# A change to a kernel

A Trainium2 kernel in raw Bass. Each change is traced through the code before it is run; then its result is given, and at the end why.

## The inputs

From the reference program:

~~~python
kernel_name = 'mk_xattn_ffn_d1_seqx_r8_3a9cbd'
~~~

The reference program's inputs, by name, type and shape:

~~~text
x: float32 [16, 64, 512]
ctx_4096: float32 [16, 64, 512]
L0_xattn_Wq: float32 [512, 4096]
L0_xattn_Wk: float32 [512, 1024]
L0_xattn_Wv: float32 [512, 1024]
L0_xattn_Wo: float32 [4096, 512]
L0_xattn_q_norm_w: float32 [128]
L0_xattn_k_norm_w: float32 [128]
L0_ffn_w_gate: float32 [1376, 512]
L0_ffn_w_up: float32 [1376, 512]
L0_ffn_w_down: float32 [512, 1376]
~~~

## The kernel

This version passes the check below. Parts that the changes do not touch are left out, as marked.

~~~python
from contextlib import ExitStack
import numpy as np
import concourse.bass as bass
from concourse import mybir
P = 128
TOK, HID = 1024, 512
TILES = TOK // P
KC = HID // P
GROUPS, HPG, HD = 8, 4, 128
NQ = 64
FF = 1376
FFC = -(-FF // P)
FFL = FF - (FFC - 1) * P
UNITS = GROUPS * TILES
LEAD = 6
ORDER = [(0, t) for t in range(LEAD)]
for i in range(TILES - LEAD):
    ORDER += [(1, i), (0, LEAD + i)]
ORDER += [(1, t) for t in range(TILES - LEAD, TILES)] + [(g, t) for g in range(2, GROUPS) for t in range(TILES)]
FIRST = [ORDER.index((g, 0)) for g in range(GROUPS)]
OPENING = ORDER.index((0, TILES - 1)) + 1
# ... lines 22 to 28 left out
NP = len(PIECES)
PARTS = (((0, 2), (2, 5), (5, 8)), ((0, 5), (5, 8))) + (((0, 8),),) * (GROUPS - 2)
MATS = (((0, 2), (2, 3), (3, 4)), ((0, 3), (3, 4))) + (((0, 4),),) * (GROUPS - 2)
CHAINS = [(g, part) for g in range(GROUPS) for part in range(len(PARTS[g]))]
# ... lines 33 to 38 left out
CTX_UNITS = (2, 4)
K_EPS = [(0, 0, 1), (0, 1, 2), (0, 2, 4), (0, 4, 6), (1, 0, 6), (0, 6, 8), (1, 6, 8)] + [(g, 0, TILES) for g in range(2, GROUPS)]
O_INV = [(0, 0, 4), (0, 4, 6), (0, 6, 8)] + [(g, 0, TILES) for g in range(1, GROUPS)]
A_FIRST = OPENING
# ... lines 43 to 58 left out
TOP, LAT = 2.0 ** 14, 2.0 ** 10
V_DROP = 2.0 ** -13
NORM_MIN = 1e-20
# ... lines 62 to 69 left out
def tile_at(n):
    return ORDER[n][1] if n < UNITS and ORDER[n][0] == 0 else None
# ... lines 72 to 74 left out
def stats_in(n):
# ... lines 76 to 79 left out
    return [(g, i) for i in {0: (0, 1), 1: (2, 3), 2: (4, 5), 3: (6, 7)}.get(j, ()) if g < GROUPS]
def splits_in(n):
# ... lines 82 to 87 left out
    return now + [(g, i) for i in {5: (0, 1), 6: (2, 3), 7: (4, 5)}.get(j, ()) if g < GROUPS]
def chain_in(n):
    g, j = n // TILES + 1, n % TILES
    if n < TILES:
        return {1: (0, 2), 3: (1, 0), 6: (1, 1)}.get(n)
    return (g, 0) if g < GROUPS and j == 4 else None
def chain_no(g, part):
    return CHAINS.index((g, part))
# ... lines 96 to 99 left out
def build(nc, x, ctx_t, w_attn, norm_w, w_ffn, out):
    es = ExitStack()
    with es:
        def sb(name, shape, dt, stack=es):
            return stack.enter_context(nc.sbuf_tensor(name, shape, dt))
        def sem(name):
            return es.enter_context(nc.semaphore(name))
# ... lines 107 to 111 left out
        ones_bf = sb("ones_bf", [P, P], BF16)
# ... lines 113 to 150 left out
        w_sum = sb("w_sum", [P, NP], BF16)
        w_norm = sb("w_norm", [P, 4], F32)
# ... lines 153 to 180 left out
        qt = sb("qt", [P, 2, 2 * HPG, NQ], F16)
        prob = sb("prob", [P, 4, P], F32)
        norm_row, wprod = prob[:, 0:2, :], prob[:, 2, :]
        ps = sb("ps", [P, 2, 4 * P], F16)
        pt = sb("pt", [P, 2, 2, 4, P], F16)
        ot = sb("ot", [P, 2, HPG * P], F16)
        sq_junk = sb("sq_junk", [P, 2 + HPG, HD], BF16)
        k_ss = sb("k_ss", [P, 2], F32)
        k_v = sb("k_v", [P, 2], F32)
        k_r = sb("k_r", [P, 2], F32)
        q_ss = sb("q_ss", [P, HPG], F32)
        q_v = sb("q_v", [P, HPG], F32)
        q_r = sb("q_r", [P, HPG], F32)
        s_max = sb("s_max", [P, 4], F32)
        s_neg = sb("s_neg", [P, 4], F32)
        p_sum = sb("p_sum", [P, 4], F32)
        p_inv = sb("p_inv", [P, 4], F32)
        def bank(name):
            return es.enter_context(nc.psum_tensor(name, [P, 512], F32))
        b_kv, b_q, b_s, b_pt, b_ot, b_o = (bank(f"b_{x}") for x in ("kv", "q", "s", "pt", "ot", "o"))
        b_up = es.enter_context(nc.psum_tensor("b_up", [P, 2, 512], F32))
        b_kvs, b_qs = (b_up[:, 1, :], b_kv), (b_pt, b_q)
        b_fsum = b_up[:, 0, TILES + 4:TILES + 7]
# ... lines 204 to 210 stand in the diff
            return [sem(f"{name}{i}") for i in range(count)]
        lat_in = sems("lat_in0 lat_in1")
        x_in, ctx_in = row_of_sems("x_in", TILES), row_of_sems("ctx_in", TILES)
        w0_in, w_in, abs_in = row_of_sems("w0_in", NP), row_of_sems("w_in", NP), row_of_sems("abs_in", 2)
        tern_in = sems("tern_in0 tern_in1")
        out_done = sems("out_done0 out_done1")
        norm_in, id_zero, id_done, id_bf_done, ones_done, half_done = sems(
            "norm_in id_zero id_done id_bf_done ones_done half_done")
        nw_step, nw_done, mask_zero, mask_done = sems("nw_step nw_done mask_zero mask_done")
        stats_done, aggr_done, var_done, neg_mean_done, rstd_done, ln_done, xn_done = sems(
            "stats_done aggr_done var_done neg_mean_done rstd_done ln_done xn_done")
        lat_hi_done, lat_lo_done, ctx_hi_done, ctx_lo_done, w_hi_done, w_lo_done = sems(
            "lat_hi_done lat_lo_done ctx_hi_done ctx_lo_done w_hi_done w_lo_done")
        w_sq_done, w_sum_done, w_stat_mm, w_norm_done, w_half_done, w_s_done, w_inv_done, k_eps_done, o_inv_done, q_eps_done = sems(
            "w_sq_done w_sum_done w_stat_mm w_norm_done w_half_done w_s_done w_inv_done k_eps_done o_inv_done q_eps_done")
        c_sq_done, c_sum_done, c_stat_mm, c_norm_done, c_half_done, c_s_done, row_s_done, row_si_done, row_sq_done, least_done, v_s_done, m_inv_done = sems(
            "c_sq_done c_sum_done c_stat_mm c_norm_done c_half_done c_s_done row_s_done row_si_done row_sq_done least_done v_s_done m_inv_done")
        kv_mm, pv_mm, s_mm, q_mm, o_mm = sems("kv_mm pv_mm s_mm q_mm o_mm")
        k_sq_done, k_sum_done, k_r_done, kn_done = sems("k_sq_done k_sum_done k_r_done kn_done")
        q_sq_done, q_sum_done, q_r_done, qn_done = sems("q_sq_done q_sum_done q_r_done qn_done")
        ks_hi_done, ks_lo_done, qs_hi_done, qs_lo_done, v_hi_done, v_lo_done = sems(
            "ks_hi_done ks_lo_done qs_hi_done qs_lo_done v_hi_done v_lo_done")
        ps_hi_done, ps_lo_done, ot_hi_done, ot_lo_done = sems("ps_hi_done ps_lo_done ot_hi_done ot_lo_done")
# ... lines 234 to 286 left out
        def _(sp):
# ... lines 288 to 344 left out
            for n in range(UNITS):
                if n >= 3:
                    turn_p(n - 3)
                if n >= 1:
                    turn_q(n - 1)
                    for g, i in splits_in(n - 1):
                        if 0 < g < GROUPS - 1:
# ... lines 352 to 364 left out
                if tile_at(n + 2) is not None:
                    turn_lat(tile_at(n + 2))
# ... lines 367 to 379 left out
            def turn_h(t):
                if t in H_ON_DVE:
                    sp.wait_ge(h_int_done, H_ON_DVE.index(t) + 1)
# ... lines 383 to 398 left out
        def _(pool):
# ... lines 400 to 408 left out
            def ln_power(t, i):
                pool.wait_ge(aggr_done, t + 1)
                pool.tensor_scalar(ln_r[:, i, 0:1], ln_mv[:, i, 1:2], LN_EPS, LAT ** -2, ALU.add, ALU.mult).then_inc(var_done, 1)
# ... lines 412 to 416 left out
            def rows_of(c):
                a, b = CTX_SETS[c]
                pool.wait_ge(c_s_done, c + 1)
                pool.tensor_scalar(least[:, a:b], c_s[:, a:b], V_DROP, V_DROP * LAT, ALU.mult, ALU.min).then_inc(least_done, 1)
                pool.wait_ge(row_s_done, b)
                pool.tensor_tensor(row_sq[:, a:b, :], row_s[:, a:b, :], row_s[:, a:b, :], ALU.mult).then_inc(row_sq_done, 1)
                pool.wait_ge(row_si_done, c + 1)
                pool.wait_ge(least_done, c + 1)
                pool.tensor_tensor(v_s[:, a:b, :], row_si[:, a:b, :],
                                   least[:, a:b].rearrange("p (t o) -> p t o", o=1).to_broadcast([P, b - a, 2]),
                                   ALU.mult).then_inc(v_s_done, 1)
            def x_power(t, i):
                pool.wait_ge(aggr_done, t + (TILES + 1))
                pool.tensor_tensor(ln_r[:, i, 0:1], ln_mv[:, i, 1:2], ln_eps[:, :], ALU.add).then_inc(var_done, 1)
                pool.tensor_tensor(ln_r[:, i, 2:3], ln_mv[:, i, 0:1], minus_one[:, :], ALU.mult).then_inc(neg_mean_done, 1)
# ... lines 432 to 435 left out
                pool.tensor_tensor(ln_r[:, i, 3:4], ln_r[:, i, 2:3], ln_r[:, i, 1:2], ALU.mult).then_inc(ln_done, 1)
            def k_power(n):
                g, t = ORDER[n]
                pool.wait_ge(k_eps_done, step_of(K_EPS, n))
                pool.wait_ge(k_sq_done, n + 1)
                pool.tensor_tensor(k_v[:, :], k_ss[:, :], k_eps[:, g % 2, t, :], ALU.add).then_inc(k_sum_done, 1)
                pool.wait_ge(k_sum_done, n + 1)
                need(pool, kn_done, 2 * n)
                pool.tensor_tensor(k_r[:, :], k_v[:, :], half[:, 0:2], ALU.pow).then_inc(k_r_done, 1)
# ... lines 445 to 452 left out
                pool.tensor_tensor(q_r[:, :], q_v[:, :], half[:, :], ALU.pow).then_inc(q_r_done, 1)
            def low_k(n):
                pool.wait_ge(ks_hi_done, n + 1)
                pool.tensor_tensor(ks[:, 1, :], kn[:, :, :].rearrange("p b d -> p (b d)"), ks[:, 0, :],
                                   ALU.subtract).then_inc(ks_lo_done, 1)
            def low_q(n):
                pool.wait_ge(qs_hi_done, n + 1)
                pool.tensor_tensor(qs[:, 1, :], qn[:, :, :].rearrange("p h d -> p (h d)"), qs[:, 0, :],
                                   ALU.subtract).then_inc(qs_lo_done, 1)
            def low_p(n):
                pool.wait_ge(ps_hi_done, n + 1)
                pool.tensor_tensor(ps[:, 1, :], prob[:, :, :].rearrange("p i k -> p (i k)"), ps[:, 0, :],
                                   ALU.subtract).then_inc(ps_lo_done, 1)
            ln_power(0, 0)
            ln_power(1, 1)
            rows_of(0)
            low_lat(1)
            rows_of(1)
            k_power(0)
            ln_power(2, 0)
            low_k(0)
            q_power(0)
            low_lat(2)
# ... lines 476 to 487 stand in the diff
                if n < UNITS:
                    q_power(n)
                if tile_at(n + 2) is not None:
                    low_lat(tile_at(n + 2))
                if tile_at(n + 3) is not None:
                    ln_power(tile_at(n + 3), tile_at(n + 3) % 2)
                if n >= 2:
                    low_p(n - 2)
            def int_h(t, i):
                pool.wait_ge(h_rounded, t + 1)
                if t >= 2:
                    pool.wait_ge(hqt_in[i], 16 * (t // 2))
                pool.tensor_tensor(hq[:, i, 0:FF], hid[:, i, :], magic_col[:, :].to_broadcast([P, FF]), ALU.subtract).then_inc(h_pool_done, 1)
            for t in range(2, 4):
                x_power(t, t % 2)
            for t in range(2, TILES):
                if t + 2 < TILES:
                    x_power(t + 2, t % 2)
                if t < TILES - 1:
                    int_h(t - 1, 1 - t % 2)
        @block.scalar
        def _(act):
            def w_squares(g, i):
                act.wait_ge(w_in[i] if g else w0_in[i], 16 * g if g else 16)
                if g == 1:
                    act.wait_ge(w_sum_done, scaled(0, i))
                elif g:
                    act.wait_ge(w_sum_done, scaled(g - 1, i))
                done = g * NP + i
                need(act, w_sq_done, done - 2)
                width = PIECES[i][1]
                act.activation(w_junk[:, done % 3, 0:width], w_loaded(g, i), ACT.Square,
                               accum_out=w_ss[:, i:i + 1]).then_inc(w_sq_done, 1)
# ... lines 521 to 527 left out
            def split_ctx(t):
                act.wait_ge(c_s_done, ctx_set(t) + 1)
                for dst, src in zip(ctx_rows(False, t), ctx_loaded(t)):
                    act.activation(dst, src, ACT.Copy, scale=c_s[:, t:t + 1]).then_inc(ctx_hi_done, 1)
# ... lines 532 to 546 left out
            def squares_k_high_v(n):
# ... lines 548 to 555 left out
                if tile_at(n) is not None:
# ... lines 557 to 561 left out
            def high_ot(n):
                act.wait_ge(pv_mm, n + 1)
                act.activation(ot[:, 0, :], b_ot[:, :], ACT.Copy, scale=1.0 / TOP).then_inc(ot_hi_done, 1)
# ... lines 565 to 572 left out
                act.wait_ge(q_mm, n + 1)
                need(act, q_sum_done, n)
                for h in range(HPG):
                    i = act.activation(sq_junk[:, 2 + h, :], b_qs[n % 2][:, h * HD:(h + 1) * HD], ACT.Square,
                                       scale=1.0 / LIFT, accum_out=q_ss[:, h:h + 1])
                i.then_inc(q_sq_done, 1)
            w_squares(0, 0)
            w_squares(0, 1)
            c_squares(0)
            w_squares(0, 2)
            split_w(0, 0)
            split_w(0, 1)
            split_ctx(0)
            w_squares(0, 3)
            w_squares(0, 4)
            c_squares(1)
            split_lat(1)
            split_w(0, 2)
            split_w(0, 3)
            split_w(0, 4)
            split_ctx(1)
            squares_k_high_v(0)
            c_squares(2)
            c_squares(3)
# ... lines 597 to 604 stand in the diff
                act.activation(xn[:, i, :], tile_cols(acc, t), ACT.Identity, scale=ln_r[:, i, 1:2],
                               bias=ln_r[:, i, 3:4]).then_inc(xn_done, 1)
            def round_x(t, i):
                act.wait_ge(x_inv_done, t + 1)
                act.activation(xn[:, i, :], xn[:, i, :], ACT.Identity, scale=fq[:, i, X_INV],
                               bias=magic_col[:, :]).then_inc(x_rounded, 1)
            def copy_xqt(t, i):
                act.wait_ge(xqt_mm, t + 1)
                act.activation(xqt[:, i, :, :].rearrange("p k r -> p (k r)"), b_xqt, ACT.Copy).then_inc(xqt_done, 1)
            def silu(t, i, c):
                act.wait_ge(gu_mm, 4 * t + (c + 1))
                if c == 0:
                    act.wait_ge(x_deq_done, t + 1)
                if 4 * t + c >= 2:
                    act.wait_ge(h_done, 4 * t + (c - 1))
                act.activation(gated[:, c % 2, :], pair(t, c)[0][:, 0:GUN], ACT.Silu,
                               scale=fq[:, i, X_DEQ_G]).then_inc(silu_done, 1)
            def round_h(t, i):
                act.wait_ge(h_inv_done, t + 1)
                act.activation(hid[:, i, :], hid[:, i, :], ACT.Identity, scale=fq[:, i, H_INV],
                               bias=magic_col[:, :]).then_inc(h_rounded, 1)
            def last_round_h():
                act.wait_ge(h_inv_done, TILES)
                for chunks in LAST_PARTS:
# ... lines 629 to 631 left out
            def last_copy_hqt():
# ... lines 633 to 638 left out
                act.activation(last[:, b[0] * P:b[-1] * P], b_ot[:, 0:full * P // 2].bitcast(BF16), ACT.Copy)
                act.activation(last[0:FFL, b[-1] * P:FFC * P], b_ot[0:FFL, full * P // 2:(full + 1) * P // 2].bitcast(BF16),
# ... lines 641 to 646 left out
                if t < TILES:
                    silu(t, i, 1)
                    round_h(t - 1, 1 - i)
                    silu(t, i, 2)
                if t + 2 < TILES:
                    x_norm(t + 2, i)
                if t < TILES:
                    silu(t, i, 3)
                if t == TILES:
                    last_round_h()
                    last_copy_hqt()
            def x_work(n):
                for i in range(2):
                    if n == X_FIRST + i + 1:
                        x_norm(i, i)
                    elif n == X_FIRST + i + 3:
                        round_x(i, i)
            def x_work(n):
                for i in range(2):
                    if n == X_FIRST + i + 1:
                        x_norm(i, i)
                    elif n == X_FIRST + i + 3:
                        round_x(i, i)
# ... lines 670 to 678 stand in the diff
                    split_w(g, i)
                squares_q(n)
                if tile_at(n + 2) is not None:
                    split_lat(tile_at(n + 2))
                if n + 1 in CTX_UNITS:
                    for t in range(*CTX_SETS[CTX_UNITS.index(n + 1) + 3]):
                        c_squares(t)
                for g, i in stats_in(n):
                    w_squares(g, i)
            for n in range(OPENING, UNITS):
                high_ot(n - 4)
                for g, i in stats_in(n):
                    w_squares(g, i)
                for g, i in splits_in(n):
                    split_w(g, i)
                squares_k_high_v(n)
                x_work(n)
                exps(n - 2)
                squares_q(n)
                for a in abs_in_unit(n):
                    abs_sums(a)
                for t in turns_of(n):
                    tern(t)
# ... lines 702 to 719 left out
        def _(dve):
            def split_w(g, i):
                dve.wait_ge(w_hi_done, g * NP + i + 1)
                dve.scalar_tensor_tensor(out=w_piece(g, True, i), in0=w_loaded(g, i), scalar=scale_of(i),
                                         in1=w_piece(g, False, i), op0=ALU.mult, op1=ALU.subtract).then_inc(w_lo_done, 1)
            def split_ctx(t):
                dve.wait_ge(ctx_hi_done, 2 * t + 2)
                for dst, src, hi in zip(ctx_rows(True, t), ctx_loaded(t), ctx_rows(False, t)):
                    i = dve.scalar_tensor_tensor(out=dst, in0=src, scalar=c_s[:, t:t + 1], in1=hi,
                                                 op0=ALU.mult, op1=ALU.subtract)
                i.then_inc(ctx_lo_done, 1)
            def ln_stats(t, i, src):
                dve.bn_stats(ln_stat[:, i, :], src).then_inc(stats_done, 1)
                dve.wait_ge(stats_done, t + 1)
                dve.tensor_copy(wait_carrier[:, :], ones[:, 0:1])
                dve.bn_aggr(ln_mv[:, i, :], ln_stat[:, i, :]).then_inc(aggr_done, 1)
            def lat_stats(t):
                dve.wait_ge(x_in[t], 16)
                ln_stats(t, t % 2, acc[:, t * HID:(t + 1) * HID])
            def norm_lat(t):
                dve.wait_ge(ln_done, t + 1)
                need(dve, lat_lo_done, t - 1)
                dve.tensor_scalar(xn[:, t % 2, :], acc[:, t * HID:(t + 1) * HID], ln_mv[:, t % 2, 0:1], ln_r[:, t % 2, 1:2],
                                  ALU.subtract, ALU.mult).then_inc(xn_done, 1)
            def w_sums(g, part):
                a, b = pieces_of(g, part)
                dve.wait_ge(w_sq_done, g * NP + b)
                need(dve, w_stat_mm, chain_no(g, part))
                dve.tensor_copy(w_sum[:, a:b], w_ss[:, a:b]).then_inc(w_sum_done, 1)
# ... lines 749 to 755 stand in the diff
                dve.tensor_scalar(w_half[:, a:b], w_norm[:, a:b].bitcast(I32), 1, EXPONENT,
                                  ALU.logical_shift_right, ALU.bitwise_and).then_inc(w_half_done, 1)
                dve.wait_ge(w_half_done, chain_no(g, part) + 1)
                dve.tensor_scalar(w_s[:, a:b].bitcast(I32), w_half[:, a:b], -1, SQRT_BITS,
                                  ALU.mult, ALU.add).then_inc(w_s_done, 1)
            def w_epsilons(g, part):
                a, b = mats(g, part)
                dve.wait_ge(w_s_done, chain_no(g, part) + 1)
                dve.tensor_scalar(w_se[:, g % 2, a:b], w_s[:, a:b], EPS_ROOT, None, ALU.mult).then_inc(w_inv_done, 1)
                dve.reciprocal(w_si[:, g % 2, a:b], w_s[:, a:b]).then_inc(w_inv_done, 1)
                dve.wait_ge(w_inv_done, 2 * chain_no(g, part) + 2)
            def q_epsilons(g):
                dve.tensor_scalar(q_eps[:, g % 2, :], lat_sq[:, :], w_se[:, g % 2, MAT_Q:MAT_Q + 1], w_se[:, g % 2, MAT_Q:MAT_Q + 1],
                                  ALU.mult, ALU.mult).then_inc(q_eps_done, 1)
            def k_epsilons(g, a, b):
                dve.tensor_scalar(k_eps[:, g % 2, a:b, :], row_sq[:, a:b, :], w_se[:, g % 2, MAT_K:MAT_K + 1], w_se[:, g % 2, MAT_K:MAT_K + 1],
                                  ALU.mult, ALU.mult).then_inc(k_eps_done, 1)
            def o_scales(g, a, b):
                dve.tensor_scalar(o_inv[:, g % 2, a:b], m_inv[:, a:b], w_si[:, g % 2, MAT_V:MAT_V + 1], w_si[:, g % 2, MAT_O:MAT_O + 1],
                                  ALU.mult, ALU.mult).then_inc(o_inv_done, 1)
            def c_sums(c):
                a, b = CTX_SETS[c]
                dve.wait_ge(c_sq_done, b)
                dve.tensor_copy(c_sum[:, a:b], c_ss[:, a:b]).then_inc(c_sum_done, 1)
            def c_norms(c):
                a, b = CTX_SETS[c]
                dve.wait_ge(c_stat_mm, c + 1)
                dve.tensor_scalar(c_norm[:, a:b], b_cstat[:, a:b], 2.0 * TOP ** -2, NORM_MIN, ALU.mult, ALU.max).then_inc(c_norm_done, 1)
            def c_scales(c):
                a, b = CTX_SETS[c]
                dve.wait_ge(c_norm_done, c + 1)
                dve.tensor_scalar(c_half[:, a:b], c_norm[:, a:b].bitcast(I32), 1, EXPONENT,
                                  ALU.logical_shift_right, ALU.bitwise_and).then_inc(c_half_done, 1)
                dve.wait_ge(c_half_done, c + 1)
                dve.tensor_scalar(c_s[:, a:b].bitcast(I32), c_half[:, a:b], -1, SQRT_BITS,
                                  ALU.mult, ALU.add).then_inc(c_s_done, 1)
            def c_rows(c):
# ... lines 793 to 795 left out
                for t in range(a, b):
                    dve.scalar_tensor_tensor(out=row_s[:, t, :], in0=of_ctx[:, :], scalar=c_s[:, t:t + 1], in1=of_lat[:, :],
                                             op0=ALU.mult, op1=ALU.add).then_inc(row_s_done, 1)
# ... lines 799 to 804 left out
            def norm_q(n):
                dve.wait_ge(q_r_done, n + 1)
                need(dve, qs_lo_done, n)
                dve.tensor_tensor(qn[:, :, :], b_qs[n % 2][:, :].rearrange("p (h d) -> p h d", h=HPG),
                                  q_r[:, :].rearrange("p (h o) -> p h o", o=1).to_broadcast([P, HPG, HD]),
                                  ALU.mult).then_inc(qn_done, 1)
# ... lines 811 to 813 left out
            def row_max(n):
# ... lines 815 to 817 left out
                dve.tensor_scalar(s_neg[:, :], s_max[:, :], s_scale, -1.0, ALU.mult, ALU.mult).then_inc(neg_done, 1)
            def norm_k(n):
# ... lines 820 to 822 left out
                for b in range(2):
                    dve.scalar_tensor_tensor(out=kn[:, b, :], in0=b_kvs[n % 2][:, 2 * b * HD:(2 * b + 1) * HD],
                                             scalar=k_r[:, b:b + 1], in1=wrow[:, :],
                                             op0=ALU.mult, op1=ALU.mult).then_inc(kn_done, 1)
# ... lines 827 to 830 left out
            def low_v(n):
                t = ORDER[n][1]
                for b in range(2):
                    i = dve.scalar_tensor_tensor(out=v_lo[:, n % 4, b, :], in0=b_kvs[n % 2][:, (2 * b + 1) * HD:(2 * b + 2) * HD],
                                                 scalar=v_s[:, t, b:b + 1], in1=v_hi[:, n % 4, b, :],
                                                 op0=ALU.mult, op1=ALU.subtract)
                i.then_inc(v_lo_done, 1)
            def low_ot(n):
                dve.wait_ge(ot_hi_done, n + 1)
                dve.scalar_tensor_tensor(out=ot[:, 1, :], in0=b_ot[:, :], scalar=1.0 / TOP, in1=ot[:, 0, :],
                                         op0=ALU.mult, op1=ALU.subtract).then_inc(ot_lo_done, 1)
            def normalise(n):
# ... lines 843 to 845 left out
                dve.scalar_tensor_tensor(out=prob[:, :, :], in0=prob[:, :, :], scalar=TOP,
                                         in1=p_inv[:, :].rearrange("p (i o) -> p i o", o=1).to_broadcast([P, 4, P]),
                                         op0=ALU.mult, op1=ALU.mult).then_inc(pn_done, 1)
# ... lines 849 to 852 left out
            def add_out(n):
# ... lines 854 to 856 left out
                dve.scalar_tensor_tensor(out=acc[:, t * HID:(t + 1) * HID], in0=b_o[:, :], scalar=o_inv[:, g % 2, t:t + 1],
                                         in1=acc[:, t * HID:(t + 1) * HID], op0=ALU.mult, op1=ALU.add).then_inc(acc_done, 1)
            dve.memset(magic_col[:, :], MAGIC)
            dve.memset(of_ctx[:, :], 0.0).then_inc(mask_zero, 1)
            dve.memset(of_lat[:, :], 0.0).then_inc(mask_zero, 1)
            dve.memset(ones_bf[:, :], 1.0)
            dve.wait_ge(mask_zero, 2)
            for f in range(2):
                dve.memset(of_ctx[NQ * f:NQ * f + NQ, f:f + 1], 1.0)
                dve.memset(of_lat[NQ * (1 - f):NQ * (1 - f) + NQ, f:f + 1], LAT).then_inc(mask_done, 1)
            dve.memset(ones[:, :], 1.0).then_inc(ones_done, 1)
            lat_stats(0)
            norm_lat(0)
            w_sums(0, 0)
            dve.wait_ge(xn_done, 1)
            dve.tensor_copy(xs[:, 0, 0, :], xn[:, 0, :]).then_inc(lat_hi_done, 1)
            dve.wait_ge(lat_hi_done, 1)
            dve.tensor_tensor(xs[:, 0, 1, :], xn[:, 0, :], xs[:, 0, 0, :], ALU.subtract).then_inc(lat_lo_done, 1)
            w_norms(0, 0)
            w_scales(0, 0)
            c_sums(0)
            w_epsilons(0, 0)
            c_norms(0)
            c_scales(0)
            lat_stats(1)
            split_w(0, 0)
# ... lines 883 to 904 stand in the diff
            dve.wait_ge(nw_step, 3)
            dve.reciprocal(wmax_inv, wmax_g).then_inc(nw_step, 1)
            dve.tensor_scalar(s_scale, wmax_g, HD ** 0.5 / LIFT ** 2, None, ALU.mult).then_inc(nw_step, 1)
            dve.wait_ge(nw_step, 5)
            dve.tensor_scalar(wrow[:, :], wprod, wmax_inv, None, ALU.mult).then_inc(nw_done, 1)
            split_w(0, 4)
            c_rows(1)
            split_ctx(1)
            lat_stats(2)
            c_sums(2)
            dve.wait_ge(nw_done, 1)
            norm_k(0)
            low_v(0)
            dve.wait_ge(row_sq_done, 2)
            k_epsilons(0, 1, 2)
            norm_lat(2)
            c_norms(2)
            c_scales(2)
            lat_stats(3)
            c_rows(2)
            dve.wait_ge(row_sq_done, 3)
            k_epsilons(0, 2, 4)
            def sums():
                dve.wait_ge(abs_done, TURNS)
                dve.tensor_reduce(fsum, asum[:, :].rearrange("p (w c) -> p w c", w=3), AX.X, ALU.add).then_inc(fsum_done, 1)
            def scales():
                dve.wait_ge(fsum_mm, 1)
                dve.tensor_scalar(wsc, b_fsum, 1.0 / (HID * FF), Q_EPS, ALU.mult, ALU.max).then_inc(wsc_done, 1)
# ... lines 933 to 952 left out
            def x_clip(t, i):
                dve.wait_ge(x_max_done, t + 1)
                dve.tensor_scalar(fq[:, i, X_SCALE], fq[:, i, X_MAX], Q_EPS, 1.0 / 127.0, ALU.max, ALU.mult).then_inc(x_clipped, 1)
            def x_scale(t, i):
                dve.wait_ge(x_clipped, t + 1)
                dve.reciprocal(fq[:, i, X_INV], fq[:, i, X_SCALE]).then_inc(x_inv_done, 1)
                dve.tensor_scalar(fq[:, i, X_DEQ], wsc[:, 0:2], fq[:, i, X_SCALE], None, ALU.mult).then_inc(x_deq_done, 1)
# ... lines 960 to 962 left out
            def gate_up(t, i, c):
# ... lines 964 to 966 left out
                dve.scalar_tensor_tensor(out=hid[:, i, c * GUN:(c + 1) * GUN], in0=pair(t, c)[1][:, 0:GUN],
                                         scalar=fq[:, i, X_DEQ_U], in1=gated[:, c % 2, :],
                                         op0=ALU.mult, op1=ALU.mult).then_inc(h_done, 1)
# ... lines 970 to 980 left out
            def h_scale(t, i):
                dve.wait_ge(h_max_done, t + 1)
                dve.tensor_scalar(fq[:, i, H_SCALE], fq[:, i, H_MAX], Q_EPS, 1.0 / 127.0, ALU.max, ALU.mult).then_inc(h_clipped, 1)
                dve.wait_ge(h_clipped, t + 1)
                dve.reciprocal(fq[:, i, H_INV], fq[:, i, H_SCALE]).then_inc(h_inv_done, 1)
                dve.tensor_scalar(fq[:, i, H_DEQS[t // 2 % 2]], fq[:, i, H_SCALE], wsc[:, 2:3], None, ALU.mult).then_inc(h_deq_done, 1)
# ... lines 987 to 994 left out
            def result(t, i):
# ... lines 996 to 999 left out
                dve.scalar_tensor_tensor(out=res[:, i, :], in0=b_o[:, :], scalar=fq[:, i, H_DEQS[t // 2 % 2]], in1=tile_cols(acc, t),
                                         op0=ALU.mult, op1=ALU.add).then_inc(res_done, 1)
# ... lines 1002 to 1036 left out
                if t < TILES:
                    gate_up(t, i, 3)
            def x_work(n):
                for i in range(2):
                    stage = n - X_FIRST - i
                    if stage == 0:
                        x_stats(i, i)
                        x_aggr(i, i)
                    elif stage == 2 and i == 0:
                        x_max(i, i)
                        x_clip(i, i)
                        x_scale(i, i)
            def scales_of(g, part):
                w_scales(g, part)
                w_epsilons(g, part)
                if g == 0:
                    for c in range(3):
                        c_least(c)
                    dve.wait_ge(m_inv_done, 3)
                    o_scales(0, 0, 4)
                if g and part == 0:
                    q_epsilons(g)
                    k_epsilons(g, 0, 6 if g == 1 else TILES)
                if g and part == len(PARTS[g]) - 1:
# ... lines 1061 to 1080 stand in the diff
                    split_w(g, i)
                if chain_in(n):
                    w_norms(*chain_in(n))
                if n in CTX_UNITS:
                    c_norms(CTX_UNITS.index(n) + 3)
                if tile_at(n + 3) is not None:
                    lat_stats(tile_at(n + 3))
                if n in CTX_UNITS:
                    c = CTX_UNITS.index(n) + 3
                    c_scales(c)
                    c_rows(c)
                if n - 1 in CTX_UNITS:
                    c = CTX_UNITS.index(n - 1) + 3
                    a, b = CTX_SETS[c]
                    dve.wait_ge(row_sq_done, c + 1)
                    k_epsilons(0, a, b)
                    if a == 6:
                        k_epsilons(1, a, b)
                    c_least(c)
                    dve.wait_ge(m_inv_done, c + 1)
                    o_scales(0, a, b)
                if chain_in(n):
                    scales_of(*chain_in(n))
                if n >= 4:
                    add_out(n - 4)
            dve.tensor_copy(ident_bf[:, :], ident[:, :]).then_inc(id_bf_done, 1)
            for n in range(OPENING, UNITS):
                chain = chain_in(n)
                if chain:
                    w_sums(*chain)
# ... lines 1111 to 1163 left out
            int_x(2, 0)
            int_h(0, 0)
            add_out(UNITS - 1)
            gate_up(1, 1, 2)
            gate_up(1, 1, 3)
            x_max(3, 1)
            dve.memset(hq[:, :, FF:FFC * P], 0.0).then_inc(pad_done, 1)
            dve.wait_ge(acc_done, UNITS)
            for t in range(2, TILES + 3):
                ff_step(t, t % 2)
        @block.tensor
        def _(pe):
            def parts(dst, hi, lo, rhi, rlo, first, last):
                pe.matmul(dst, hi, rhi, start=first, stop=False)
                pe.matmul(dst, hi, rlo, start=False, stop=False)
                return pe.matmul(dst, lo, rhi, start=False, stop=last)
            def transpose_x(t, i):
                pe.wait_ge(x_int_done, t + 1)
                for k in range(KC):
                    m = pe.transpose(b_xqt[:, k * P:(k + 1) * P], xq[:, i, k * P:(k + 1) * P], ident_bf[:, :])
                m.then_inc(xqt_mm, 1)
            def w_stat(g, part):
                a, b = mats(g, part)
# ... lines 1187 to 1197 stand in the diff
                pe.wait_ge(c_sum_done, c + 1)
                need(pe, c_norm_done, c)
                pe.matmul(b_cstat[:, a:b], ones_bf[:, :], c_sum[:, a:b], start=True, stop=True).then_inc(c_stat_mm, 1)
            def keep_running(count):
                for _ in range(count):
                    pe.matmul(b_o[:, 0:P], ones[:, :], ones[:, :], start=True, stop=True)
            def kv_rows(n):
                if 0 < n < 4:
                    keep_running(4)
                need(pe, v_lo_done, n - 1)
                g, t = ORDER[n]
                for b in range(2):
                    for k in range(KC):
                        hi, lo = (w_cols(g, half, 0, 2 * WK).rearrange("p (a k d) -> p a k d", a=2, k=KC)[:, :, k, :]
                                  for half in (False, True))
# ... lines 1213 to 1220 stand in the diff
                    keep_running(3)
                need(pe, qn_done, n - 1)
                g, t = ORDER[n]
                for k in range(KC):
                    c = QCOL + k * HPG * HD
                    if n == 0 and k < 3:
                        keep_running(2 if k else 3)
                        pe.wait_ge(w_lo_done, 3 + k)
                    i = parts(b_qs[n % 2][:, :], lat_cols(False, k, t), lat_cols(True, k, t),
                              w_cols(g, False, c, HPG * HD), w_cols(g, True, c, HPG * HD), k == 0, k == KC - 1)
                i.then_inc(q_mm, 1)
            def pv(n):
                pe.wait_ge(pt_in[n % 2], 16 * (n // 2 + 1))
                need(pe, ot_lo_done, n)
                for b in range(2):
                    hi, lo = (pt[:, n % 2, half, 2 * b:2 * b + 2, :].rearrange("p i r -> p (i r)") for half in range(2))
                    i = parts(b_ot[:, :].rearrange("p (h b t) -> p h b t", h=HPG, b=2)[:, :, b, :], v_hi[:, n % 4, b, :], v_lo[:, n % 4, b, :],
                              hi, lo, True, True)
                i.then_inc(pv_mm, 1)
            def scores(n):
                pe.wait_ge(qt_in, n * 32 + 32)
                pe.wait_ge(kt_in[n % 2], 16 * (n // 2 + 1))
                need(pe, exp_done, n)
# ... lines 1244 to 1246 left out
                              qt[:, b, h:h + 2, :].rearrange("p h t -> p (h t)"),
                              qt[:, b, HPG + h:HPG + h + 2, :].rearrange("p h t -> p (h t)"),
                              kt[:, n % 2, b, :], kt[:, n % 2, 2 + b, :], True, True)
                i.then_inc(s_mm, 1)
            def out_product(n):
                pe.wait_ge(ot_lo_done, n + 1)
                need(pe, acc_done, n)
                g = ORDER[n][0]
                for h in range(HPG):
                    i = parts(b_o[:, :], ot[:, 0, h * P:(h + 1) * P], ot[:, 1, h * P:(h + 1) * P],
                              w_cols(g, False, OCOL + h * HID, HID), w_cols(g, True, OCOL + h * HID, HID),
                              h == 0, h == HPG - 1)
                i.then_inc(o_mm, 1)
            pe.wait_ge(ones_done, 1)
            keep_running(9)
            w_stat(0, 0)
            keep_running(1)
            c_stat(0)
            keep_running(8)
            for n in range(UNITS):
                g, t = ORDER[n]
                if n == FIRST[g]:
                    pe.wait_ge(w_lo_done, g * NP + 2)
# ... lines 1270 to 1278 stand in the diff
                    w_stat(*chain_in(n))
                if g and n == FIRST[g]:
                    pe.wait_ge(w_lo_done, g * NP + 5)
                queries(n)
                if n == 0:
# ... lines 1284 to 1290 stand in the diff
                    pe.matmul(b_fsum, ones[:, :], fsum, start=True, stop=True).then_inc(fsum_mm, 1)
                if n == T_FIRST:
                    pe.wait_ge(wsc_done, 1)
                if n >= 4:
                    if n - 4 in FIRST:
                        pe.wait_ge(w_lo_done, (ORDER[n - 4][0] + 1) * NP)
                    out_product(n - 4)
                if n >= 3:
                    pv(n - 3)
            def gate_up(t, i, c):
                if c == 0 and t < 2:
                    pe.wait_ge(xqt_done, t + 1)
                elif c == 0:
                    pe.wait_ge(xqt_in[i], 8 * t - 8 * i)
                need(pe, h_done, used_by(t, c))
                for w, b in enumerate(pair(t, c)):
                    for k in range(KC):
                        at = w * FPAD + k * GSTRIDE + c * GUN
                        m = pe.matmul(b[:, 0:GUN], xqt[:, i, k, :], w_tern[:, at:at + GUN],
                                      start=(k == 0), stop=(k == KC - 1))
                m.then_inc(gu_mm, 1)
            def last_transpose_h():
                for part, chunks in enumerate(LAST_PARTS):
                    pe.wait_ge(h_int_done, len(H_ON_DVE) + part)
                    for c in chunks:
                        w = P if c < FFC - 1 else FFL
                        at = (c - chunks[0]) * P
                        b = (b_pt, b_ot)[part][:, :].bitcast(BF16)
# ... lines 1319 to 1370 left out
def kernel(**inputs):
# ... lines 1372 to 1376 left out
    wk = a["L0_xattn_Wk"].reshape(KC, P, GROUPS, HD).transpose(2, 1, 0, 3).reshape(GROUPS, P, WK)
    wv = a["L0_xattn_Wv"].reshape(KC, P, GROUPS, HD).transpose(2, 1, 0, 3).reshape(GROUPS, P, WK)
    wq = a["L0_xattn_Wq"].reshape(KC, P, GROUPS, HPG * HD).transpose(2, 1, 0, 3).reshape(GROUPS, P, WQ)
    wo = a["L0_xattn_Wo"].reshape(GROUPS, HPG, HD, HID).transpose(0, 2, 1, 3).reshape(GROUPS, P, WO)
    w_attn = np.concatenate([wk, wv, wq, wo], axis=2).reshape(GROUPS * P, WG)
# ... lines 1382 to 1397 left out
~~~

## The check

Each version is built for the chip and then run in the instruction-level simulator with its race detector on. The run must end, and the outputs must be finite and agree with the reference within bounds. A version can fail by a data race, a semaphore race, a deadlock, NaN or inf, wrong values, a read of memory that it has not written, or a refusal by the build. The simulator fills memory that was never written with NaN and refuses most reads of bytes that still belong to an earlier tile. The race detector takes semaphore waits and drains, with what follows from them, as order. Queue order serves between TensorE's matmuls and transposes, except in the row-tile case below; on another engine it does not order a compute instruction's write after an earlier compute instruction's read, whatever the distance. It also counts as data races, when nothing orders them, two engines on one PSUM bank and 32-partition quadrant, reads included; two matmuls from different row tiles of one tiling mode into one bank and quadrant; and two Pool instructions in which different Q7 cores both read or both write the same 16 partitions, the cores being counted from each operand's start partition. A wait on an engine's compute instruction covers its earlier compute instructions. Most reads of SBUF or PSUM bytes last written under another tensor's name are refused, padding included.

## Change 1, to the kernel above

~~~diff
--- before.py
+++ after.py
@@ -204,7 +204,7 @@
         b_xqt = b_pt[:, 0:HID // 2].bitcast(BF16)
         b_pairs = ((b_kv, b_up[:, 0, :]), (b_q, b_up[:, 1, :]), (b_pt, b_s))
         b_cstat = b_up[:, 0, 0:TILES]
-        b_wstat = b_up[:, 0, TILES:TILES + 4]
+        b_wstats = (b_ot[:, 0:4],) + (b_up[:, 0, TILES:TILES + 4],) * (GROUPS - 1)
         def sems(names):
             return [sem(name) for name in names.split()]
         def row_of_sems(name, count):
@@ -476,12 +476,15 @@
             rows_of(2)
             ln_power(3, 1)
             for n in range(1, UNITS + 2):
+                if n == 1:
+                    k_power(1)
                 if n < UNITS + 1:
                     low_q(n - 1)
                 if X_FIRST < n <= X_FIRST + 2:
                     x_power(n - X_FIRST - 1, n - X_FIRST - 1)
+                if 1 < n < UNITS:
+                    k_power(n)
                 if n < UNITS:
-                    k_power(n)
                     low_k(n)
                 if n - 1 in CTX_UNITS:
                     rows_of(CTX_UNITS.index(n - 1) + 3)
@@ -597,8 +600,6 @@
             squares_q(0)
             w_squares(0, 5)
             split_lat(2)
-            w_squares(0, 6)
-            w_squares(0, 7)
             act.wait_ge(nw_done, 1)
             def x_norm(t, i):
                 act.wait_ge(ln_done, t + (TILES + 1))
@@ -670,9 +671,13 @@
             for n in range(1, OPENING):
                 if n >= 4:
                     high_ot(n - 4)
+                if n > 1 and tile_at(n + 1) is not None:
+                    split_ctx(tile_at(n + 1))
                 squares_k_high_v(n)
-                if tile_at(n + 1) is not None:
-                    split_ctx(tile_at(n + 1))
+                if n == 1:
+                    split_ctx(2)
+                    w_squares(0, 6)
+                    w_squares(0, 7)
                 if n >= 2:
                     exps(n - 2)
                 for g, i in splits_in(n):
@@ -749,7 +754,7 @@
             def w_norms(g, part):
                 a, b = mats(g, part)
                 dve.wait_ge(w_stat_mm, chain_no(g, part) + 1)
-                dve.tensor_scalar(w_norm[:, a:b], b_wstat[:, a:b], 2.0 * TOP ** -2, NORM_MIN, ALU.mult, ALU.max).then_inc(w_norm_done, 1)
+                dve.tensor_scalar(w_norm[:, a:b], b_wstats[g][:, a:b], 2.0 * TOP ** -2, NORM_MIN, ALU.mult, ALU.max).then_inc(w_norm_done, 1)
             def w_scales(g, part):
                 a, b = mats(g, part)
                 dve.wait_ge(w_norm_done, chain_no(g, part) + 1)
@@ -883,22 +888,22 @@
             split_w(0, 1)
             split_ctx(0)
             norm_lat(1)
+            w_sums(0, 1)
+            c_sums(1)
             c_rows(0)
-            w_sums(0, 1)
             dve.wait_ge(norm_in, 16)
             dve.tensor_tensor(wprod, norm_row[:, 0, :], norm_row[:, 1, :], ALU.mult).then_inc(nw_step, 1)
             dve.wait_ge(nw_step, 1)
             dve.tensor_reduce(wmax, wprod, AX.X, ALU.max, apply_absolute_value=True).then_inc(nw_step, 1)
             w_norms(0, 1)
             w_scales(0, 1)
-            c_sums(1)
+            c_norms(1)
+            c_scales(1)
             w_epsilons(0, 1)
             q_epsilons(0)
             dve.wait_ge(row_sq_done, 1)
             k_epsilons(0, 0, 1)
             split_w(0, 2)
-            c_norms(1)
-            c_scales(1)
             dve.wait_ge(nw_step, 2)
             dve.tensor_scalar(wmax_g, wmax, 1e-30, None, ALU.max).then_inc(nw_step, 1)
             split_w(0, 3)
@@ -1061,20 +1066,20 @@
                     o_scales(g, 0, TILES)
             for n in range(1, OPENING):
                 norm_q(n - 1)
+                if tile_at(n + 1) is not None:
+                    split_ctx(tile_at(n + 1))
+                if tile_at(n + 2) is not None:
+                    norm_lat(tile_at(n + 2))
+                if chain_in(n):
+                    w_sums(*chain_in(n))
+                if n in CTX_UNITS:
+                    c_sums(CTX_UNITS.index(n) + 3)
                 if n >= 4:
                     low_ot(n - 4)
                 if n >= 2:
                     row_max(n - 2)
-                if n in CTX_UNITS:
-                    c_sums(CTX_UNITS.index(n) + 3)
-                if chain_in(n):
-                    w_sums(*chain_in(n))
                 norm_k(n)
                 low_v(n)
-                if tile_at(n + 1) is not None:
-                    split_ctx(tile_at(n + 1))
-                if tile_at(n + 2) is not None:
-                    norm_lat(tile_at(n + 2))
                 if n >= 2:
                     normalise(n - 2)
                 for g, i in splits_in(n):
@@ -1187,11 +1192,11 @@
                 pe.wait_ge(w_sum_done, chain_no(g, part) + 1)
                 need(pe, w_norm_done, chain_no(g, part))
                 if a == 0:
-                    i = pe.matmul(b_wstat[:, 0:2], ones_bf[:, :], w_sum[:, 0:2], start=True, stop=True)
+                    i = pe.matmul(b_wstats[g][:, 0:2], ones_bf[:, :], w_sum[:, 0:2], start=True, stop=True)
                 for m in range(max(a, 2), b):
                     for c in range(3):
                         col = 3 * m - 4 + c
-                        i = pe.matmul(b_wstat[:, m:m + 1], ones_bf[:, :], w_sum[:, col:col + 1], start=(c == 0), stop=(c == 2))
+                        i = pe.matmul(b_wstats[g][:, m:m + 1], ones_bf[:, :], w_sum[:, col:col + 1], start=(c == 0), stop=(c == 2))
                 i.then_inc(w_stat_mm, 1)
             def c_stat(c):
                 a, b = CTX_SETS[c]
@@ -1213,8 +1218,10 @@
                         i = parts(b_kvs[n % 2][:, 2 * b * HD:2 * (b + 1) * HD],
                                   kv_cols(False, k, t, b), kv_cols(True, k, t, b),
                                   hi, lo, k == 0, k == KC - 1)
-                        if n == 0 and b == 0 and k == 0:
+                        if n == 0 and b == 0 and k == 1:
                             w_stat(0, 1)
+                        if n == 0 and b == 0 and k == 3:
+                            c_stat(1)
                 i.then_inc(kv_mm, 1)
             def queries(n):
                 if 0 < n < 4:
@@ -1270,9 +1277,9 @@
                 if g == 0:
                     pe.wait_ge(lat_in[t % 2], 16 * (t // 2 + 1))
                     pe.wait_ge(ctx_lo_done, t + 1)
+                if n == 2:
+                    w_stat(0, 2)
                 kv_rows(n)
-                if n == 0:
-                    c_stat(1)
                 if n >= 2:
                     scores(n - 2)
                 if n >= OPENING and chain_in(n):
@@ -1284,7 +1291,7 @@
                     c_stat(2)
                 if n in CTX_UNITS:
                     c_stat(CTX_UNITS.index(n) + 3)
-                if n < OPENING and chain_in(n):
+                if 1 < n < OPENING and chain_in(n):
                     w_stat(*chain_in(n))
                 if n == T_FIRST - 1:
                     pe.wait_ge(fsum_done, 1)
~~~

### Trace

1. The hunks in order.
 - `b_wstat` becomes `b_wstats`: group 0 uses `b_ot[:, 0:4]`, groups 1 to 7 keep `b_up[:, 0, 8:12]`.
 - Pool: `k_power(1)` moves ahead of `low_q(0)`.
 - ACT: `w_squares(0, 6)` and `(0, 7)` move into unit 1. `split_ctx` moves ahead of `squares_k_high_v(n)` for n > 1.
 - DVE `w_norms`: new operand.
 - DVE opening: `c_sums(1)`, `c_norms(1)`, `c_scales(1)` move earlier.
 - DVE loop: `split_ctx`, `norm_lat`, `w_sums`, `c_sums` move ahead of `low_ot` and `row_max`.
 - PE `w_stat`: new operand. `w_stat(0, 1)` follows k = 1, `c_stat(1)` follows k = 3 inside `kv_rows(0)`, and `w_stat(0, 2)` moves to the head of unit 2.

2. Indices. The tuple has 1 + 7 = 8 entries for g = 0..7. `MATS[0]` is (0,2), (2,3), (3,4), so all columns stay within 0:4. m = 2 reads `w_sum` columns 2 to 4 and m = 3 reads 5 to 7, matching `PARTS[0]`. Every `b_ot` column that DVE reads was written by PE under that tensor's name. fp32 PSUM operands suit both engines.

3. Can `w_stat` in `b_ot` collide with DVE reading the same bank? `need(pe, w_norm_done, chain_no(g, part))` makes `w_stat(0, 1)` wait for 1 and `w_stat(0, 2)` for 2, so each earlier read has finished. DVE reads after `w_stat_mm` reaches 1, 2, 3. The reads close.

4. Can `pv(0)` overwrite `b_ot` while `w_norms(0, 2)` still reads? `pv(0)` is issued in PE unit 3, behind `pt_in[0]` at 16. That load carries the probabilities from `normalise(0)`, issued in DVE unit 2, after `w_norms(0, 2)` in DVE unit 1. A wait on a DVE instruction covers earlier ones, so the read is ordered. `high_ot(0)` waits for `pv_mm`, hence never overlaps the statistics.

5. What of bank 0 of `b_up`? `c_stat(1)` needs `c_norm_done` 1 and `c_sum_done` 2. Group 0 statistics no longer live there. `w_stat(1, 0)` in unit 3 waits for `w_sum_done` 4, from DVE unit 3, after `c_norms(3)` in unit 2. `c_stat(4)` in unit 4 waits for `c_sum_done` 5, after `w_norms(1, 0)`. `w_stat(1, 1)` in unit 6 waits for `w_sum_done` 5, after `c_norms(4)`. The swap of `w_sums` and `c_sums` never matters, since chain units are 1, 3, 6 and context units 2, 4.

6. Does a start flag inside `kv_rows(0)` damage its accumulation? `b_kvs[0]` is `b_up[:, 1, :]`, bank 1. `w_stat(0, 1)` writes the `b_ot` bank and `c_stat(1)` writes bank 0. The Trainium skill on PSUM says a first matmul clears bits only in its own bank and quadrants. The open sum after k = 1 survives. `i` in `kv_rows` remains the last `parts` result, so `kv_mm` is attached properly.

7. Opening deadlock check. PE enters `kv_rows(0)` after `w_lo_done` 2, `ctx_lo_done` 1 and the latent load, all supplied before DVE reaches `w_norms(0, 1)`. `w_sums(0, 1)` and `c_sums(1)` come before it too. `c_sums(1)` needs `c_sq_done` 2, from ACT's `c_squares(1)`, whose visible predecessors need only the chains already finished. `c_norms(1)` needs `c_stat_mm` 2, issued in `kv_rows(0)`. No cycle.

8. Unit 1 deadlock check. DVE runs `norm_q(0)`, `split_ctx(2)`, `norm_lat(3)`, `w_sums(0, 2)`. `split_ctx(2)` waits for `ctx_hi_done` 6; ACT gives it after `squares_k_high_v(1)`, which follows `kv_rows(1)`. `w_sums(0, 2)` waits for `w_sq_done` 8; ACT gives 7 and 8 immediately after that split, before any `exps`. Then `norm_k(1)` needs `k_r_done` 2 from Pool. Later `w_norms(0, 2)` waits for `w_stat_mm` 3, which now needs PE at the head of unit 2: tile 2's latent load (turned in SP unit 0) and `ctx_lo_done` 3, issued earlier in DVE unit 1. `w_sum_done` 3 is earlier as well. Closed.

9. Pool: does `k_power(1)` overwrite `k_v` while the power of unit 0 reads it? Queue order would not suffice. The opening's `low_k(0)` waits for `ks_hi_done` 1, a product of `norm_k(0)`, which consumes `k_r` of unit 0. That lies between the two calls. `need(pool, kn_done, 2)` guards `k_r`. `k_epsilons(0, 1, 2)` is in the DVE opening. `k_sq_done` 2 depends on `kv_rows(1)`, not on `low_q(0)`. For `q_v`, `low_q(n - 1)` still precedes `q_power(n)`.

10. Later units: can `split_ctx` ahead of `low_ot` lock? In unit 6, DVE waits for ACT's `split_ctx(6)`? ORDER[7] is (0,6), so yes. ACT first does `high_ot(2)`, needing `pv_mm` 3 from PE unit 5. `low_ot(1)` from DVE unit 5 has already passed. At unit 4, `high_ot(0)` needs PE unit 3, whose `w_stat(1, 0)` is fed by DVE unit 3. ACT's previous `exps(n - 3)` has its `row_max` from DVE unit n - 1.

11. Do the earlier `w_sums` and `c_sums` wait for ACT work behind `exps(n - 2)`? `c_squares(4)`, `(5)` run in ACT unit 1 and `(6)`, `(7)` in unit 3, each one unit ahead. `w_sums(1, 0)` in unit 3 needs `w_sq_done` 13. If piece 4 were squared only in ACT unit 3, `exps(1)` would need the later `row_max(1)`. The opening table of `stats_in` is left out. The printed steady table finishes its squares a unit before the chain.

12. Memory reuse. Does ACT's earlier split overwrite a tile that `kv_rows(n)` reads? Unit 6 is (1,0), so context tile 0 must persist after all splits up to tile 6; a small ring is excluded. `ctx_rows` itself is left out. PSUM reuse does not lean on the split: `need(pe, v_lo_done, n - 1)` and `need(pe, qn_done, n - 1)` guard `b_kvs` and `b_qs`. `norm_lat(n + 2)` finds `ln_power(n + 2)` in Pool unit n - 1, and its own `lat_lo_done` wait guards `xn`.

13. No certain fault was met. The riskiest new access is the statistic in `b_ot`, closed by `need(pe, w_norm_done, chain_no(g, part))` and by the `pt_in` wait of `pv(0)`. The remaining doubt is the unseen `stats_in` opening against the earlier `w_sums(1, 0)`. The forecast is a pass.

Verdict before the run: it passes the check (chance of passing: 80 in 100).

### Result

The version passed the check.

## Why change 1 passed

A near version failed with a data race:

~~~text
PsumBankConflict: PSUM bank conflict (core 0): DVE READ(b_up) and the earlier PE WRITE(b_up) both use PSUM bank 6, partitions 0-31, and nothing orders them: the earlier instruction is PE instruction #36 and engine DVE is only synchronized with PE instructions through #29.
Prior Instruction I-7293 :  PE Matmult wait:S[c_norm_done]>=1 out=[dt.float32@b_up_set+1:[[1024, 128], [1, 1]]] in=[dt.bfloat16@c_sum_set+1:[[8, 128], [1, 1]], dt.bfloat16@ones_bf_set:[[128, 128], [1, 128]]] start_tensor_calc=True stop_tensor_calc=True tile_size=(128, 128) tile_position=(0, 0)  update:S[c_stat_mm]++1
[cut]
~~~

From that version to this one:

~~~diff
--- before.py
+++ after.py
@@ -205,5 +205,5 @@
         b_pairs = ((b_kv, b_up[:, 0, :]), (b_q, b_up[:, 1, :]), (b_pt, b_s))
         b_cstat = b_up[:, 0, 0:TILES]
-        b_wstat = b_up[:, 0, TILES:TILES + 4]
+        b_wstats = (b_ot[:, 0:4],) + (b_up[:, 0, TILES:TILES + 4],) * (GROUPS - 1)
         def sems(names):
             return [sem(name) for name in names.split()]
@@ -755,5 +755,5 @@
                 a, b = mats(g, part)
                 dve.wait_ge(w_stat_mm, chain_no(g, part) + 1)
-                dve.tensor_scalar(w_norm[:, a:b], b_wstat[:, a:b], 2.0 * TOP ** -2, NORM_MIN, ALU.mult, ALU.max).then_inc(w_norm_done, 1)
+                dve.tensor_scalar(w_norm[:, a:b], b_wstats[g][:, a:b], 2.0 * TOP ** -2, NORM_MIN, ALU.mult, ALU.max).then_inc(w_norm_done, 1)
             def w_scales(g, part):
                 a, b = mats(g, part)
@@ -1193,9 +1193,9 @@
                 need(pe, w_norm_done, chain_no(g, part))
                 if a == 0:
-                    i = pe.matmul(b_wstat[:, 0:2], ones_bf[:, :], w_sum[:, 0:2], start=True, stop=True)
+                    i = pe.matmul(b_wstats[g][:, 0:2], ones_bf[:, :], w_sum[:, 0:2], start=True, stop=True)
                 for m in range(max(a, 2), b):
                     for c in range(3):
                         col = 3 * m - 4 + c
-                        i = pe.matmul(b_wstat[:, m:m + 1], ones_bf[:, :], w_sum[:, col:col + 1], start=(c == 0), stop=(c == 2))
+                        i = pe.matmul(b_wstats[g][:, m:m + 1], ones_bf[:, :], w_sum[:, col:col + 1], start=(c == 0), stop=(c == 2))
                 i.then_inc(w_stat_mm, 1)
             def c_stat(c):
~~~

The weak place is the first pass of `kv_rows(0)`. PE issues `w_stat(0, 1)` after k = 1 and `c_stat(1)` after k = 3, while DVE waits only for `w_stat_mm` 2 before `w_norms(0, 1)` reads.

Before the change, `c_sums(1)` stood behind `w_norms(0, 1)` on DVE, so `pe.wait_ge(c_sum_done, c + 1)` held `c_stat(1)` until that read had finished. The change moves `c_sums(1)` ahead of it, and that protection goes. What remains for `c_stat(1)` is `c_sum_done` 2 and `c_norm_done` 1, both met before the read.

The near version kept both statistics in `b_up[:, 0, ...]`. Its message names this pair: a PE write to `b_up` at column 1 with `wait:S[c_norm_done]>=1`, PE instruction #36. Counting matmuls from 1, `w_stat(0, 1)` ends at 29 and `c_stat(1)` is 36, which fits "only synchronized with PE instructions through #29". The columns differ, but the bank and partitions are the same.

`b_wstats = (b_ot[:, 0:4],) + ...` puts the group 0 read in another bank. The deciding rule, stated by the check and by the Trainium skill's PSUM page, is that two engines need an order per bank and 32-partition quadrant, not per address.

On a chip. No chip run of this version is shown, and a pass in the simulator leaves that open.

The trace in hindsight. The forecast was right. Step 5 decided it with "Group 0 statistics no longer live there", and step 6 confirmed that `w_stat(0, 1)`, `c_stat(1)` and the open sum use three different banks. The trace did not state that the early `c_sums(1)` had removed the old order before `w_norms(0, 1)`, and step 13 ranked the reuse of `b_ot` as riskiest instead of this pair.

Steps 4, 9, 11 and 12 rest partly on left-out lines: the `pt_in` load, the `ks_hi_done` producer, the opening table of `stats_in`, and `ctx_rows`. The pass settles in the simulator the doubt of step 11: `w_sq_done` 13 arrives without a deadlock.

To carry over. When a DVE step that feeds a PE matmul is moved ahead of a DVE read of PSUM, check whether its semaphore was what kept that matmul out of the bank being read, even at other columns.
